# Ordering the reuse of the output staging tile y between VectorE and the SP store queue

A Trainium2 kernel in raw Bass, reviewed for correctness before it was run.

## The reference

~~~python
import numpy as np
import jax
import jax.numpy as jnp
def _softmax(x, axis=-1):
    return jax.nn.softmax(x, axis=axis)
def _gelu(x):
    return jax.nn.gelu(x, approximate=True)
def _silu(x):
    return jax.nn.silu(x)
def _sigmoid(x):
    return jax.nn.sigmoid(x)
def _layernorm(x, axis=-1, eps=1e-05):
    m = jnp.mean(x, axis=axis, keepdims=True)
    v = jnp.var(x, axis=axis, keepdims=True)
    return (x - m) / jnp.sqrt(v + eps)
def _scatter_add(tgt, idx, src, axis=0):
    return tgt.at[idx].add(src)
def _segment_sum(src, seg, n):
    return jax.ops.segment_sum(src, seg, n)
kernel_name = 'mk_adaln_ffn_d1_seqx_r4_23ee62'
def setup_inputs(seed: int=0):
    np.random.seed(seed)
    _w = jnp.asarray
    def _rec_inputs():
        import jax
        import jax.numpy as jnp
        _rk = jax.random.key(seed)
        x = -0.0003929 + 0.9999 * jax.random.normal(jax.random.fold_in(_rk, 1), (2, 1024, 256), jnp.float32)
        _lenS = 1024 - jax.random.randint(jax.random.fold_in(_rk, 7), (2,), 0, max(1, 1024 // 4) + 1, jnp.int32)
        _lenS2 = 1024 - jax.random.randint(jax.random.fold_in(_rk, 8), (2,), 0, max(1, 1024 // 4) + 1, jnp.int32)
        cond_256 = -0.0209273 + 1.04763 * jax.random.normal(jax.random.fold_in(_rk, 11), (2, 64), jnp.float32)
        return (x, cond_256)
    x, cond_256 = _rec_inputs()
    def _L0_cond_setup():
        import jax, jax.numpy as jnp
        import numpy as np
        EPS = 1e-08
        def hamilton(q1, q2):
            w1, x1, y1, z1 = (q1[..., i, :] for i in range(4))
            w2, x2, y2, z2 = (q2[..., i, :] for i in range(4))
            w = w1 * w2 - x1 * x2 - y1 * y2 - z1 * z2
            x = w1 * x2 + x1 * w2 + y1 * z2 - z1 * y2
            y = w1 * y2 - x1 * z2 + y1 * w2 + z1 * x2
            z = w1 * z2 + x1 * y2 - y1 * x2 + z1 * w2
            return jnp.stack([w, x, y, z], axis=-2)
        def _normalize(q):
            return q / jnp.sqrt(jnp.sum(q * q, axis=0, keepdims=True) + EPS)
        key = jax.random.key(seed)
        k1, k2, k3, k4 = jax.random.split(key, 4)
        B, T, d_model = (4, 1024, 256)
        quat_dim = d_model // 4
        x = jax.random.normal(k1, (B, T, d_model), dtype=jnp.float32)
        q_left = jax.random.normal(k2, (4, quat_dim), dtype=jnp.float32)
        q_right = jax.random.normal(k3, (4, quat_dim), dtype=jnp.float32)
        spectral_gate = jax.random.uniform(k4, (1, 1, 1, quat_dim), dtype=jnp.float32)
        return {'x': x, 'q_left': q_left, 'q_right': q_right, 'spectral_gate': spectral_gate}
    _L0_cond_all = _L0_cond_setup()
    _L0_cond_in = {k: v for k, v in _L0_cond_all.items() if k in ('q_right', 'spectral_gate')}
    del _L0_cond_all
    def _L0_ffn_setup():
        import jax, jax.numpy as jnp
        import numpy as np
        E = 8
        key = jax.random.key(seed)
        k0, k1, k2, k3 = jax.random.split(key, 4)
        B, S, H, F = (4, 1024, 256, 1024)
        x = jax.random.normal(k0, (B, S, H), jnp.float32)
        Wr = jax.random.normal(k1, (E, H), jnp.float32) * 0.02
        W1 = jax.random.normal(k2, (E, H, F), jnp.float32) * 0.02
        b1 = jnp.zeros((E, F), jnp.float32)
        W2 = jax.random.normal(k3, (E, F, H), jnp.float32) * 0.02
        b2 = jnp.zeros((E, H), jnp.float32)
        return {'x': x, 'Wr': Wr, 'W1': W1, 'b1': b1, 'W2': W2, 'b2': b2}
    _L0_ffn_all = _L0_ffn_setup()
    _L0_ffn_in = {k: v for k, v in _L0_ffn_all.items() if k in ('Wr', 'W1', 'b1', 'W2', 'b2')}
    del _L0_ffn_all
    return {'x': x, 'cond_256': cond_256, 'L0_cond_q_right': _L0_cond_in['q_right'], 'L0_cond_spectral_gate': _L0_cond_in['spectral_gate'], 'L0_ffn_Wr': _L0_ffn_in['Wr'], 'L0_ffn_W1': _L0_ffn_in['W1'], 'L0_ffn_b1': _L0_ffn_in['b1'], 'L0_ffn_W2': _L0_ffn_in['W2'], 'L0_ffn_b2': _L0_ffn_in['b2']}
def reference(x, cond_256, L0_cond_q_right, L0_cond_spectral_gate, L0_ffn_Wr, L0_ffn_W1, L0_ffn_b1, L0_ffn_W2, L0_ffn_b2):
    import jax
    import jax.numpy as jnp
    def _L0_cond_ref(x, q_left, q_right, spectral_gate):
        import jax, jax.numpy as jnp
        import numpy as np
        EPS = 1e-08
        def hamilton(q1, q2):
            w1, x1, y1, z1 = (q1[..., i, :] for i in range(4))
            w2, x2, y2, z2 = (q2[..., i, :] for i in range(4))
            w = w1 * w2 - x1 * x2 - y1 * y2 - z1 * z2
            x = w1 * x2 + x1 * w2 + y1 * z2 - z1 * y2
            y = w1 * y2 - x1 * z2 + y1 * w2 + z1 * x2
            z = w1 * z2 + x1 * y2 - y1 * x2 + z1 * w2
            return jnp.stack([w, x, y, z], axis=-2)
        def _normalize(q):
            return q / jnp.sqrt(jnp.sum(q * q, axis=0, keepdims=True) + EPS)
        B, T, d_model = x.shape
        quat_dim = d_model // 4
        x_quat = x.reshape(B, T, 4, quat_dim)
        x_spectral = jnp.fft.fft(x_quat, axis=1)
        x_filtered = jnp.fft.ifft(x_spectral * spectral_gate, axis=1).real.astype(x.dtype)
        q_left_n = _normalize(q_left)
        q_right_n = _normalize(q_right)
        conj_sign = jnp.array([1.0, -1.0, -1.0, -1.0], dtype=x.dtype)[:, None]
        q_right_conj = q_right_n * conj_sign
        x_right = hamilton(x_filtered, q_right_conj)
        x_rotated = hamilton(q_left_n, x_right)
        return x_rotated.reshape(B, T, d_model)
    def _L0_ffn_ref(x, Wr, W1, b1, W2, b2):
        import jax, jax.numpy as jnp
        import numpy as np
        E = 8
        B, S, H = x.shape
        xf = x.reshape(-1, H)
        probs = jax.nn.softmax(xf @ Wr.T, axis=-1)
        eid = E - 1
        h = jax.nn.gelu(xf @ W1[eid] + b1[eid], approximate=False)
        y = (h @ W2[eid] + b2[eid]) * probs[:, eid:eid + 1]
        return y.reshape(B, S, H)
    x = x + _L0_ffn_ref(_L0_cond_ref(x, cond_256, L0_cond_q_right, L0_cond_spectral_gate), L0_ffn_Wr, L0_ffn_W1, L0_ffn_b1, L0_ffn_W2, L0_ffn_b2)
    return x
_drawn_inputs = setup_inputs
def setup_inputs(seed=0):
    import zlib
    import numpy as np
    out = dict(_drawn_inputs(seed))
    spreads = {'L0_ffn_b1': (0.0, 0.8), 'L0_ffn_b2': (0.0, 0.613)}
    factors = {'cond_256': 4.916,
     'L0_cond_q_right': 4.464,
     'L0_cond_spectral_gate': 7.619,
     'L0_ffn_Wr': 8.0,
     'L0_ffn_W1': 4.579,
     'L0_ffn_W2': 4.243}
    for name, (base, spread) in spreads.items():
        noise = np.random.default_rng([zlib.crc32(name.encode()), seed]).standard_normal(out[name].shape)
        drawn = base * np.exp(spread * noise) if base else spread * noise
        out[name] = jnp.asarray(drawn.astype(out[name].dtype))
    for name, factor in factors.items():
        out[name] = (out[name] * factor).astype(out[name].dtype)
    return out
~~~

## The kernel before

This version failed with a data race:

~~~text
RaceCondition: Single-core race (core 0)
WRITE(y) without proper synchronization with prior op READ(y) that updates stored to 48, but this WRITE only waited on stored >= 32. The prior op is SDMA packets on HWDGE queue of SP (qSPDynamicHW) engines 0,1,2,3,4,5,6,7,8,9,10,11,12,13,14,15 (#9 on engine 0).
Prior Instruction I-76 :  SP DMACopy out=[dt.float32@out_set:R[SP_tmp_74][[1024, 128], [1, 1024]], R64[SP_bcreg1_lo:SP_bcreg1_hi]] in=[dt.float32@y_set:[[1024, 128], [1, 1024]], R64[SP_bcreg1_lo:SP_bcreg1_hi]] queue=qSPDynamicHW mode=Copy oob_is_err=True cce_op=AluOpType.bypass single_packet=False ant_dge_precooked=True  update:S[stored]+=16
Current Instruction I-424 : DVE TensorScalarPtr wait:S[rest_ready]>=4 out=[dt.float32@y_set:[[1024, 128], [1, 256]]] in=[dt.float32@acc0_set:[[512, 128], [1, 256]], dt.float32@prob_set:[[4, 128], [1, 1]], dt.float32@rest_set:[[1024, 128], [1, 256]]] op0=AluOpType.mult reverse0=False op1=AluOpType.add reverse1=False apply_transpose=False is_tensor_scalar_addr=False is_scalar_tensor_tensor=True is_tensor_tensor_scan=False negate_second_output=False  update:S[y_ready]++1
~~~

~~~python
from contextlib import ExitStack
import numpy as np
import concourse.bass as bass
from concourse import mybir
F32 = mybir.dt.float32
F32R = mybir.dt.float32r
ALU = mybir.AluOpType
ACT = mybir.ActivationFunctionType
AX = mybir.AxisListType
P = 128
EPS = 1e-8
def lane_selection(n_quat):
    w, x, y, z = 2, 3, 4, 5
    B = [[(w, 1), (x, 1), (y, 1), (z, 1)],
         [(x, -1), (w, 1), (z, -1), (y, 1)],
         [(y, -1), (z, 1), (w, 1), (x, -1)],
         [(z, -1), (y, -1), (x, 1), (w, 1)]]
    J = [[0, -1, -1, -1], [1, 0, -1, 1], [1, 1, 0, -1], [1, -1, 1, 0]]
    sel = np.zeros((14, 16 + 7), np.float32)
    for half in range(2):
        for ko in range(2):
            o = 2 * ko + half
            for c in range(n_quat):
                row, sign = B[o][c]
                sel[7 * half + row, 4 * ko + c] += sign
                for k in range(4):
                    row, sign = B[k][c]
                    sel[7 * half + row, 8 + 4 * ko + c] += J[o][k] * sign
        for r in range(7):
            sel[7 * half + r, 16 + r] = 1
    return sel
def adaln_ffn(nc, x, cond, q_right, gate, Wr, W1, b1, W2, b2, sel, out):
    n_batch, n_seq, C = x.shape
    n_experts, _, F = W1.shape
    E7 = n_experts - 1
    LANES = C // 4
    BLOCK = 512
    N_BLOCKS = n_batch * n_seq // BLOCK
    TT = BLOCK // P
    KC = C // P
    FT = F // P
    SLOTS = 4
    LAG = 2
    TAIL = LAG + 1
    NE = n_experts
    CHUNKS = [(0, NE + 2 * P), (NE + 2 * P, 3 * P), (NE + 5 * P, 3 * P)]
    assert C == 2 * P and CHUNKS[-1][0] + CHUNKS[-1][1] == NE + F and FT % SLOTS == 0
    x_blocks = x.rearrange("a (b p j) c -> (a b) p j c", p=P, j=TT)
    out_blocks = out.rearrange("a (b p j) c -> (a b) p j c", p=P, j=TT)
    with ExitStack() as ctx:
        def sb(name, shape, dt=F32):
            return ctx.enter_context(nc.sbuf_tensor(name, shape, dt))
        def sem(name):
            return ctx.enter_context(nc.semaphore(name))
        ident = sb("ident", [P, P])
        lane_eye = sb("lane_eye", [P, LANES])
        q_rows = sb("q_rows", [14, P])
        sel_sb = sb("sel_sb", [14, 23])
        coef = sb("coef", [P, 23])
        squares = sb("squares", [P, 6])
        norms = sb("norms", [P, 2])
        inv_norms = sb("inv_norms", [P, 2])
        minus_half = sb("minus_half", [P, 2])
        vJB = sb("vJB", [P, 8])
        M_raw = sb("M_raw", [P, 8])
        M_lane = sb("M_lane", [P, 8])
        R = sb("R", [P, 2 * 4, LANES])
        small_rows = sb("small_rows", [FT, C + P])
        w_cat = sb("w_cat", [P, KC, NE + F])
        b1_cols = sb("b1_cols", [P, FT])
        b2_all = sb("b2_all", [P, C])
        w2 = sb("w2", [P, FT, C])
        w1_hi = sb("w1_hi", [P, KC, F], F32R)
        w1_lo = sb("w1_lo", [P, KC, F], F32R)
        wr_hi_lo = sb("wr_hi_lo", [P, KC, 2 * NE], F32R)
        w2_hi = sb("w2_hi", [P, FT, C], F32R)
        w2_lo = sb("w2_lo", [P, FT, C], F32R)
        x_in = sb("x_in", [P, TT, C])
        xT_hi = sb("xT_hi", [P, KC, BLOCK], F32R)
        xT_lo = sb("xT_lo", [P, KC, BLOCK], F32R)
        h_all = sb("h_all", [P, SLOTS, BLOCK])
        h_hi = sb("h_hi", [P, SLOTS, BLOCK], F32R)
        h_lo = sb("h_lo", [P, SLOTS, BLOCK], F32R)
        logitsT = sb("logitsT", [2 * NE, BLOCK])
        logits = sb("logits", [P, TT, NE])
        logit_max = sb("logit_max", [P, TT])
        shifted = sb("shifted", [P, TT, NE])
        e_const = sb("e_const", [P, 1])
        exps = sb("exps", [P, TT, NE])
        exp_sum = sb("exp_sum", [P, TT])
        inv_sum = sb("inv_sum", [P, TT])
        prob = sb("prob", [P, TT])
        prob_b2 = sb("prob_b2", [P, TT, C])
        rest = sb("rest", [P, TT, C])
        y = sb("y", [P, TT, C])
        acc = [ctx.enter_context(nc.psum_tensor(f"acc{i}", [P, 512], F32)) for i in range(2)]
        pre = [ctx.enter_context(nc.psum_tensor(f"pre{i}", [P, 512], F32)) for i in range(2)]
        xT_ps = [ctx.enter_context(nc.psum_tensor(f"xT_ps{i}", [P, 512], F32)) for i in range(2)]
        lT_ps = ctx.enter_context(nc.psum_tensor("lT_ps", [2 * NE, BLOCK], F32))
        small_ps = ctx.enter_context(nc.psum_tensor("small_ps", [P, 512], F32))
        coef_ps = small_ps[:, 0:23]
        wrT_ps = small_ps[:, 32:32 + KC * NE].rearrange("p (k e) -> p k e", k=KC)
        b1_ps = small_ps[:, 64:64 + FT]
        logits_ps = small_ps[:, 128:128 + TT * 2 * NE].rearrange("p (j e) -> p j e", j=TT)
        fold_banks = [acc, pre, acc]
        q_zeroed = sem("q_zeroed")
        q_loaded = sem("q_loaded")
        small_loaded = sem("small_loaded")
        w1_loaded = [sem(f"w1_loaded{i}") for i in range(len(CHUNKS))]
        x_loaded = sem("x_loaded")
        w2_loaded = sem("w2_loaded")
        b2_loaded = sem("b2_loaded")
        stored = sem("stored")
        zeroed = sem("zeroed")
        ident_ready = sem("ident_ready")
        consts_ready = sem("consts_ready")
        inv_norms_ready = sem("inv_norms_ready")
        w2_hi_ready = sem("w2_hi_ready")
        w2_lo_ready = sem("w2_lo_ready")
        coef_done = sem("coef_done")
        small_transposed = sem("small_transposed")
        small_copied = sem("small_copied")
        step = sem("step")
        norms_ready = sem("norms_ready")
        R_ready = sem("R_ready")
        folded = sem("folded")
        fold_hi_ready = sem("fold_hi_ready")
        fold_lo_ready = sem("fold_lo_ready")
        xT_done = sem("xT_done")
        xT_hi_ready = sem("xT_hi_ready")
        xT_lo_ready = sem("xT_lo_ready")
        logitsT_done = sem("logitsT_done")
        logitsT_copied = sem("logitsT_copied")
        logits_done = sem("logits_done")
        logits_summed = sem("logits_summed")
        max_ready = sem("max_ready")
        shifted_ready = sem("shifted_ready")
        exps_ready = sem("exps_ready")
        sum_ready = sem("sum_ready")
        inv_sum_ready = sem("inv_sum_ready")
        prob_ready = sem("prob_ready")
        prob_b2_ready = sem("prob_b2_ready")
        rest_ready = sem("rest_ready")
        pre_done = sem("pre_done")
        h_hi_ready = sem("h_hi_ready")
        h_ready = sem("h_ready")
        h_lo_ready = sem("h_lo_ready")
        acc_done = sem("acc_done")
        y_ready = sem("y_ready")
        block = ctx.enter_context(nc.Block())
        def chunk_cols(i):
            start, n = CHUNKS[i]
            skip = NE if i == 0 else 0
            return start + skip - NE, n - skip, skip
        @block.sync
        def _(sp):
            def load_w1(i):
                at, n, _ = chunk_cols(i)
                sp.dma_start(w_cat[:, :, NE + at:NE + at + n],
                             W1[E7, :, at:at + n].rearrange("(k p) f -> p k f", p=P)).then_inc(w1_loaded[i], 16)
            sp.dma_start(x_in[:, :, :], x_blocks[0]).then_inc(x_loaded, 16)
            for i in range(len(CHUNKS)):
                load_w1(i)
            with sp.Fori(1, N_BLOCKS) as b:
                sp.wait_ge(rest_ready, b)
                sp.dma_start(x_in[:, :, :], x_blocks[b]).then_inc(x_loaded, 16)
                sp.wait_ge(y_ready, TT * b)
                sp.dma_start(out_blocks[b - 1], y[:, :, :]).then_inc(stored, 16)
            sp.wait_ge(y_ready, TT * N_BLOCKS)
            sp.dma_start(out_blocks[N_BLOCKS - 1], y[:, :, :]).then_inc(stored, 16)
            sp.wait_ge(stored, 16 * N_BLOCKS)
        @block.gpsimd
        def _(pool):
            nc.gpsimd.memset(ident[:, :], 0.0).then_inc(zeroed, 1)
            pool.wait_ge(zeroed, 1)
            nc.gpsimd.affine_select(out=ident[:, :], in_=ident[:, :], compare_op=ALU.not_equal, fill=1.0,
                                    base=0, pattern=[[-1, P]], channel_multiplier=1).then_inc(ident_ready, 1)
            pool.wait_ge(ident_ready, 1)
            nc.gpsimd.memset(minus_half[:, :], -0.5).then_inc(consts_ready, 1)
            nc.gpsimd.memset(e_const[:, :], float(np.e)).then_inc(consts_ready, 1)
            nc.gpsimd.tensor_tensor(lane_eye[:, :], ident[:, 0:LANES], ident[:, LANES:2 * LANES],
                                    ALU.add).then_inc(consts_ready, 1)
            pool.wait_ge(consts_ready, 3)
            pool.wait_ge(norms_ready, 1)
            nc.gpsimd.tensor_tensor(inv_norms[:, :], norms[:, :], minus_half[:, :], ALU.pow).then_inc(inv_norms_ready, 1)
            for i in range(2):
                half = slice(i * FT // 2, (i + 1) * FT // 2)
                pool.wait_ge(w2_hi_ready, i + 1)
                nc.gpsimd.tensor_tensor(w2_lo[:, half, :], w2[:, half, :], w2_hi[:, half, :].bitcast(F32),
                                        ALU.subtract).then_inc(w2_lo_ready, 1)
            def softmax_and_rest(b):
                pool.wait_ge(max_ready, b + 1)
                nc.gpsimd.tensor_tensor(shifted[:, :, :], logits[:, :, :],
                                        logit_max[:, :].unsqueeze(2).to_broadcast([P, TT, NE]),
                                        ALU.subtract).then_inc(shifted_ready, 1)
                pool.wait_ge(shifted_ready, b + 1)
                nc.gpsimd.tensor_tensor(exps[:, :, :], e_const[:, :].unsqueeze(2).to_broadcast([P, TT, NE]),
                                        shifted[:, :, :], ALU.pow).then_inc(exps_ready, 1)
                pool.wait_ge(prob_ready, b + 1)
                if isinstance(b, int):
                    pool.wait_ge(b2_loaded, 16)
                nc.gpsimd.tensor_tensor(prob_b2[:, :, :], b2_all[:, :].unsqueeze(1).to_broadcast([P, TT, C]),
                                        prob[:, :].unsqueeze(2).to_broadcast([P, TT, C]),
                                        ALU.mult).then_inc(prob_b2_ready, 1)
                pool.wait_ge(prob_b2_ready, b + 1)
                if not isinstance(b, int):
                    pool.wait_ge(y_ready, TT * b)
                pool.wait_ge(x_loaded, 16 * b + 16)
                nc.gpsimd.tensor_tensor(rest[:, :, :], prob_b2[:, :, :], x_in[:, :, :], ALU.add).then_inc(rest_ready, 1)
            softmax_and_rest(0)
            with pool.Fori(1, N_BLOCKS) as b:
                softmax_and_rest(b)
        @block.scalar
        def _(act):
            act.wait_ge(q_zeroed, 1)
            for half in range(2):
                lanes = slice(half * LANES, (half + 1) * LANES)
                at = 7 * half
                act.dma_start(q_rows[at:at + 2, lanes], cond).then_inc(q_loaded, 16)
                act.dma_start(q_rows[at + 2:at + 6, lanes], q_right).then_inc(q_loaded, 16)
                act.dma_start(q_rows[at + 6:at + 7, lanes], gate[0, 0]).then_inc(q_loaded, 16)
            act.dma_start(sel_sb[:, :], sel).then_inc(q_loaded, 16)
            act.dma_start(small_rows[:, 0:C], Wr).then_inc(small_loaded, 16)
            act.dma_start(small_rows[:, C:C + P], b1[E7].rearrange("(t p) -> t p", p=P)).then_inc(small_loaded, 16)
            act.dma_start(w2[:, :, :], W2[E7].rearrange("(t p) c -> p t c", p=P)).then_inc(w2_loaded, 16)
            act.dma_start(b2_all[:, :], b2[E7:E7 + 1, :].to_broadcast([P, C])).then_inc(b2_loaded, 16)
            def split_x(b):
                for k in range(KC):
                    act.wait_ge(xT_done, KC * b + k + 1)
                    if k == 0 and not isinstance(b, int):
                        act.wait_ge(pre_done, FT * b)
                    nc.scalar.activation(xT_hi[:, k, :], xT_ps[k][:, :], ACT.Copy).then_inc(xT_hi_ready, 1)
            def hidden(b):
                act.wait_ge(logitsT_done, b + 1)
                if not isinstance(b, int):
                    act.wait_ge(logits_done, b)
                nc.scalar.activation(logitsT[:, :], lT_ps[:, :], ACT.Copy).then_inc(logitsT_copied, 1)
                for f in range(FT):
                    act.wait_ge(pre_done, FT * b + f + 1)
                    if not (isinstance(b, int) and f < SLOTS):
                        act.wait_ge(acc_done, FT * b + f + 1 - SLOTS)
                    s = f % SLOTS
                    nc.scalar.activation(h_hi[:, s, :], pre[f % 2][:, :], ACT.Gelu,
                                         bias=b1_cols[:, f:f + 1]).then_inc(h_hi_ready, 1)
                    nc.scalar.activation(h_all[:, s, :], pre[f % 2][:, :], ACT.Gelu,
                                         bias=b1_cols[:, f:f + 1]).then_inc(h_ready, 1)
            split_x(0)
            for i in range(len(CHUNKS)):
                at, n, skip = chunk_cols(i)
                for k in range(KC):
                    act.wait_ge(folded, KC * i + k + 1)
                    if i == 0:
                        nc.scalar.activation(wr_hi_lo[:, k, 0:NE], fold_banks[i][k][:, 0:NE],
                                             ACT.Copy).then_inc(fold_hi_ready, 1)
                    nc.scalar.activation(w1_hi[:, k, at:at + n], fold_banks[i][k][:, skip:skip + n],
                                         ACT.Copy).then_inc(fold_hi_ready, 1)
            act.wait_ge(small_copied, 2)
            hidden(0)
            with act.Fori(1, N_BLOCKS) as b:
                split_x(b)
                hidden(b)
        @block.vector
        def _(dve):
            nc.vector.memset(q_rows[:, :], 0.0).then_inc(q_zeroed, 1)
            dve.wait_ge(small_transposed, 1)
            nc.vector.tensor_copy(w_cat[:, :, 0:NE], wrT_ps).then_inc(small_copied, 1)
            nc.vector.tensor_copy(b1_cols[:, :], b1_ps).then_inc(small_copied, 1)
            chain = [0]
            def link(instruction):
                chain[0] += 1
                instruction.then_inc(step, 1)
                dve.wait_ge(step, chain[0])
            dve.wait_ge(coef_done, 1)
            link(nc.vector.tensor_copy(coef[:, :], coef_ps))
            a, v, g = coef[:, 16:17], coef[:, 17:18], coef[:, 22:23]
            link(nc.vector.tensor_tensor(squares[:, :], coef[:, 16:22], coef[:, 16:22], ALU.mult))
            nc.vector.tensor_reduce(norms[:, 0:1], squares[:, 0:2], AX.X, ALU.add)
            link(nc.vector.tensor_reduce(norms[:, 1:2], squares[:, 2:6], AX.X, ALU.add))
            nc.vector.tensor_scalar(norms[:, :], norms[:, :], EPS, None, ALU.add).then_inc(norms_ready, 1)
            link(nc.vector.tensor_scalar(vJB[:, :], coef[:, 8:16], v, None, ALU.mult))
            link(nc.vector.scalar_tensor_tensor(out=M_raw[:, :], in0=coef[:, 0:8], scalar=a, in1=vJB[:, :],
                                                op0=ALU.mult, op1=ALU.add))
            dve.wait_ge(inv_norms_ready, 1)
            link(nc.vector.tensor_scalar(M_lane[:, :], M_raw[:, :], g, inv_norms[:, 0:1], ALU.mult, ALU.mult))
            dve.wait_ge(consts_ready, 3)
            nc.vector.scalar_tensor_tensor(
                out=R[:, :, :], in0=lane_eye[:, :].unsqueeze(1).to_broadcast([P, 8, LANES]),
                scalar=inv_norms[:, 1:2], in1=M_lane[:, :].unsqueeze(2).to_broadcast([P, 8, LANES]),
                op0=ALU.mult, op1=ALU.mult).then_inc(R_ready, 1)
            def split_x(b):
                for k in range(KC):
                    dve.wait_ge(xT_hi_ready, KC * b + k + 1)
                    nc.vector.tensor_tensor(xT_lo[:, k, :], xT_ps[k][:, :], xT_hi[:, k, :].bitcast(F32),
                                            ALU.subtract).then_inc(xT_lo_ready, 1)
            def finish(b):
                dve.wait_ge(acc_done, FT * b)
                dve.wait_ge(rest_ready, b)
                if not isinstance(b, int):
                    dve.wait_ge(stored, 16 * b - 16)
                for j in range(TT):
                    nc.vector.scalar_tensor_tensor(
                        out=y[:, j, :], in0=acc[j // 2][:, (j % 2) * C:(j % 2 + 1) * C],
                        scalar=prob[:, j:j + 1], in1=rest[:, j, :], op0=ALU.mult, op1=ALU.add).then_inc(y_ready, 1)
            def low_hidden(b, f):
                s = f % SLOTS
                dve.wait_ge(h_ready, FT * b + f + 1)
                nc.vector.tensor_tensor(h_lo[:, s, :], h_all[:, s, :], h_hi[:, s, :].bitcast(F32),
                                        ALU.subtract).then_inc(h_lo_ready, 1)
            def hidden_and_softmax(b):
                low_hidden(b, 0)
                dve.wait_ge(logits_done, b + 1)
                nc.vector.tensor_reduce(logits[:, :, :], logits_ps.rearrange("p j (h e) -> p j e h", h=2),
                                        AX.X, ALU.add).then_inc(logits_summed, 1)
                dve.wait_ge(logits_summed, b + 1)
                nc.vector.tensor_reduce(logit_max[:, :], logits[:, :, :], AX.X, ALU.max).then_inc(max_ready, 1)
                for f in range(1, 5):
                    low_hidden(b, f)
                dve.wait_ge(exps_ready, b + 1)
                nc.vector.tensor_reduce(exp_sum[:, :], exps[:, :, :], AX.X, ALU.add).then_inc(sum_ready, 1)
                dve.wait_ge(sum_ready, b + 1)
                nc.vector.reciprocal(inv_sum[:, :], exp_sum[:, :]).then_inc(inv_sum_ready, 1)
                dve.wait_ge(inv_sum_ready, b + 1)
                nc.vector.tensor_tensor(prob[:, :], exps[:, :, E7], inv_sum[:, :], ALU.mult).then_inc(prob_ready, 1)
                for f in range(5, FT):
                    low_hidden(b, f)
            split_x(0)
            n_hi = 0
            for i in range(len(CHUNKS)):
                at, n, skip = chunk_cols(i)
                for k in range(KC):
                    n_hi += 2 if i == 0 else 1
                    dve.wait_ge(fold_hi_ready, n_hi)
                    if i == 0:
                        nc.vector.tensor_tensor(wr_hi_lo[:, k, NE:2 * NE], fold_banks[i][k][:, 0:NE],
                                                wr_hi_lo[:, k, 0:NE].bitcast(F32), ALU.subtract).then_inc(fold_lo_ready, 1)
                    nc.vector.tensor_tensor(w1_lo[:, k, at:at + n], fold_banks[i][k][:, skip:skip + n],
                                            w1_hi[:, k, at:at + n].bitcast(F32), ALU.subtract).then_inc(fold_lo_ready, 1)
            dve.wait_ge(w2_loaded, 16)
            for i in range(2):
                half = slice(i * FT // 2, (i + 1) * FT // 2)
                nc.vector.tensor_copy(w2_hi[:, half, :], w2[:, half, :]).then_inc(w2_hi_ready, 1)
            hidden_and_softmax(0)
            with dve.Fori(1, N_BLOCKS) as b:
                split_x(b)
                finish(b)
                hidden_and_softmax(b)
            finish(N_BLOCKS)
        @block.tensor
        def _(pe):
            pe.wait_ge(ident_ready, 1)
            pe.wait_ge(small_loaded, 32)
            for k in range(KC):
                nc.tensor.transpose(wrT_ps[:, k, :], small_rows[:, k * P:(k + 1) * P], ident[0:NE, 0:NE])
            nc.tensor.transpose(b1_ps, small_rows[:, C:C + P], ident[0:FT, 0:FT]).then_inc(small_transposed, 1)
            pe.wait_ge(q_loaded, 7 * 16)
            pe.wait_ge(small_copied, 2)
            nc.tensor.matmul(coef_ps, q_rows[:, :], sel_sb[:, :], start=True, stop=True).then_inc(coef_done, 1)
            def transpose_x(b):
                pe.wait_ge(x_loaded, 16 * b + 16)
                for k in range(KC):
                    if not isinstance(b, int):
                        pe.wait_ge(xT_lo_ready, KC * b)
                    for j in range(TT):
                        last = nc.tensor.transpose(xT_ps[k][:, j * P:(j + 1) * P],
                                                   x_in[:, j, k * P:(k + 1) * P], ident[:, :])
                    last.then_inc(xT_done, 1)
            def fold(i):
                start, n = CHUNKS[i]
                pe.wait_ge(w1_loaded[i], 16)
                if i == 2:
                    pe.wait_ge(fold_lo_ready, 2 * KC)
                for kc in range(KC):
                    for ko in range(KC):
                        last = nc.tensor.matmul(fold_banks[i][kc][:, 0:n],
                                                R[:, 4 * ko + 2 * kc:4 * ko + 2 * kc + 2, :],
                                                w_cat[:, ko, start:start + n], start=(ko == 0), stop=(ko == KC - 1))
                    last.then_inc(folded, 1)
            def router(b):
                if isinstance(b, int):
                    pe.wait_ge(fold_lo_ready, 2 * KC)
                else:
                    pe.wait_ge(logitsT_copied, b)
                for k in range(KC):
                    pe.wait_ge(xT_hi_ready, KC * b + k + 1)
                    nc.tensor.matmul(lT_ps[:, :], wr_hi_lo[:, k, :], xT_hi[:, k, :], start=(k == 0), stop=False)
                for k in range(KC):
                    pe.wait_ge(xT_lo_ready, KC * b + k + 1)
                    last = nc.tensor.matmul(lT_ps[:, :], wr_hi_lo[:, k, :], xT_lo[:, k, :], start=False,
                                            stop=(k == KC - 1))
                last.then_inc(logitsT_done, 1)
            def wait_for_logits(b):
                pe.wait_ge(logitsT_copied, b + 1)
                if not isinstance(b, int):
                    pe.wait_ge(logits_summed, b)
            def transpose_logits(b):
                for j in range(TT):
                    last = nc.tensor.transpose(logits_ps[:, j, :], logitsT[:, j * P:(j + 1) * P],
                                               ident[0:2 * NE, 0:2 * NE])
                last.then_inc(logits_done, 1)
            def first_product(b, f):
                bank = pre[f % 2]
                cols = slice(f * P, (f + 1) * P)
                if not (isinstance(b, int) and f < 2):
                    pe.wait_ge(h_ready, FT * b + f - 1)
                for n, (w, xT) in enumerate(((w1_hi, xT_hi), (w1_hi, xT_lo), (w1_lo, xT_hi))):
                    for k in range(KC):
                        last = nc.tensor.matmul(bank[:, :], w[:, k, cols], xT[:, k, :],
                                                start=(n == 0 and k == 0), stop=(n == 2 and k == KC - 1))
                last.then_inc(pre_done, 1)
            def second_product(b, f):
                s = f % SLOTS
                if f == 0 and not isinstance(b, int):
                    pe.wait_ge(y_ready, TT * b)
                pe.wait_ge(h_hi_ready, FT * b + f + 1)
                for j in range(TT):
                    half = acc[j // 2][:, (j % 2) * C:(j % 2 + 1) * C]
                    for n, w in enumerate((w2_hi, w2_lo)):
                        nc.tensor.matmul(half, h_hi[:, s, j * P:(j + 1) * P], w[:, f, :],
                                         start=(f == 0 and j % 2 == 0 and n == 0), stop=False, skip_group_check=True)
                pe.wait_ge(h_lo_ready, FT * b + f + 1)
                for j in range(TT):
                    half = acc[j // 2][:, (j % 2) * C:(j % 2 + 1) * C]
                    last = nc.tensor.matmul(half, h_lo[:, s, j * P:(j + 1) * P], w2_hi[:, f, :], start=False,
                                            stop=(f == FT - 1), skip_group_check=True)
                last.then_inc(acc_done, 1)
            def products(b):
                for f in range(FT):
                    if f == 1:
                        wait_for_logits(b)
                    first_product(b, f)
                    if f == 1:
                        transpose_logits(b)
                    if f >= LAG and f - LAG < FT - TAIL:
                        if isinstance(b, int) and f == LAG:
                            pe.wait_ge(w2_lo_ready, 2)
                        second_product(b, f - LAG)
            transpose_x(0)
            pe.wait_ge(R_ready, 1)
            pe.wait_ge(small_copied, 1)
            for i in range(len(CHUNKS)):
                fold(i)
            router(0)
            pe.wait_ge(fold_lo_ready, KC * (len(CHUNKS) + 1))
            products(0)
            with pe.Fori(1, N_BLOCKS) as b:
                transpose_x(b)
                for f in range(FT - TAIL, FT):
                    second_product(b - 1, f)
                router(b)
                products(b)
            for f in range(FT - TAIL, FT):
                second_product(N_BLOCKS - 1, f)
_INS = ["x", "cond_256", "L0_cond_q_right", "L0_cond_spectral_gate", "L0_ffn_Wr", "L0_ffn_W1", "L0_ffn_b1",
        "L0_ffn_W2", "L0_ffn_b2"]
def kernel(**inputs):
    import concourse.bacc as _bacc
    from concourse.bass_utils import run_bass_kernel_spmd as _run
    nc = _bacc.Bacc("TRN2", target_bir_lowering=False, num_devices=1)
    arrays, args = {}, []
    for name in _INS:
        arrays[f"in_{name}"] = np.ascontiguousarray(inputs[name])
    arrays["lane_selection"] = lane_selection(4)
    for name, a in arrays.items():
        args.append(nc.dram_tensor(name, a.shape, mybir.dt.from_np(a.dtype), kind="ExternalInput").ap())
    out = nc.dram_tensor("out", inputs["x"].shape, F32, kind="ExternalOutput").ap()
    adaln_ffn(nc, *args, out)
    r = _run(nc, [arrays], core_ids=[0])
    return r.results[0]["out"]
~~~

## The change

The kernel folds the quaternion rotation and the spectral gate into the FFN and router weights, then streams four blocks of 512 tokens through router, GELU FFN and residual, with raw semaphores between the engines. The change makes every rewrite of the single-buffered tile `y` wait for the store that last read it, the final block after the loop included. `stored` begins with one increment from a small VectorE memset of `y`, so one expression, `16 * (b - 1) + 1`, serves the first trip, the later trips and the peeled call. The closing wait on SP counts the extra increment.

~~~diff
--- before.py
+++ after.py
@@ -167,9 +167,9 @@
                 sp.wait_ge(y_ready, TT * b)
                 sp.dma_start(out_blocks[b - 1], y[:, :, :]).then_inc(stored, 16)
             sp.wait_ge(y_ready, TT * N_BLOCKS)
             sp.dma_start(out_blocks[N_BLOCKS - 1], y[:, :, :]).then_inc(stored, 16)
-            sp.wait_ge(stored, 16 * N_BLOCKS)
+            sp.wait_ge(stored, 16 * N_BLOCKS + 1)
         @block.gpsimd
         def _(pool):
             nc.gpsimd.memset(ident[:, :], 0.0).then_inc(zeroed, 1)
             pool.wait_ge(zeroed, 1)
@@ -261,8 +261,9 @@
                 hidden(b)
         @block.vector
         def _(dve):
             nc.vector.memset(q_rows[:, :], 0.0).then_inc(q_zeroed, 1)
+            nc.vector.memset(y[:, 0, 0:1], 0.0).then_inc(stored, 1)
             dve.wait_ge(small_transposed, 1)
             nc.vector.tensor_copy(w_cat[:, :, 0:NE], wrT_ps).then_inc(small_copied, 1)
             nc.vector.tensor_copy(b1_cols[:, :], b1_ps).then_inc(small_copied, 1)
             chain = [0]
@@ -294,10 +295,9 @@
                                             ALU.subtract).then_inc(xT_lo_ready, 1)
             def finish(b):
                 dve.wait_ge(acc_done, FT * b)
                 dve.wait_ge(rest_ready, b)
-                if not isinstance(b, int):
-                    dve.wait_ge(stored, 16 * b - 16)
+                dve.wait_ge(stored, 16 * (b - 1) + 1)
                 for j in range(TT):
                     nc.vector.scalar_tensor_tensor(
                         out=y[:, j, :], in0=acc[j // 2][:, (j % 2) * C:(j % 2 + 1) * C],
                         scalar=prob[:, j:j + 1], in1=rest[:, j, :], op0=ALU.mult, op1=ALU.add).then_inc(y_ready, 1)
~~~

## The check

The check is the build for the chip, then a run in the instruction-level simulator with its race detector on. The run must end, and the outputs must be finite and agree with the reference within bounds. The ways it can end:

A. it passes
B. a data race: two accesses to the same memory (SBUF, PSUM or DRAM) that nothing orders, a PSUM bank conflict among them
C. a semaphore race: a wait that different increments can meet, or an increment or clear that is not ordered with a wait and can change what the wait sees
D. deadlock or hang: instructions wait on each other for ever, whether the build finds the cycle, the simulator stops, or the run times out
E. NaN or inf turns up in an output or on the way
F. wrong values: finite, but they differ from the reference by more than the check allows
G. a read of memory that was never written or still holds another tile's data, or an access out of bounds
H. the build refuses the kernel: no space, an operand or instruction that the hardware rules do not allow, or a check of the builder such as low-precision accumulation
I. the chip stops the program with an error

## The review, before the run

N_BLOCKS = 2·1024/512 = 4, TT = 4, FT = 8. The loops run b = 1..3, and `finish(4)` follows the VectorE loop.

**Tile `y` and `stored` (the changed area).** VectorE writes `y` in `finish`, and SP's store DMA reads it. In the earlier version `finish(N_BLOCKS)` received a Python int and skipped the wait, so the third store (32→48) was unordered with the last write. Now `dve.wait_ge(stored, 16 * (b - 1) + 1)` always runs.
- The memset takes `stored` to 1. `finish(1)` waits for 1.
- Store of block 0 takes it to 17. `finish(2)` waits for 17.
- Store of block 1 takes it to 33. `finish(3)` waits for 33.
- Store of block 2 takes it to 49. `finish(4)` waits for 49.
- Store of block 3 takes it to 65. SP ends on `16 * N_BLOCKS + 1` = 65.

Each wait equals the full total, so no partial set of the 16 engine increments can satisfy it.

**Can another increment meet a wait early?** Store b+1 is issued only after `sp.wait_ge(y_ready, ...)`. That needs all four writes of `finish`, and those come after the wait for store b. Only one store is therefore in flight at a time.

The memset's +1 precedes every DMA increment: `finish(1)` waits for `stored >= 1`, then raises `y_ready`, then SP issues the first store. The same wait orders the memset of `y[:, 0, 0:1]` before the first real write of those bytes.

**Mixing kinds of increment.** This is the place that deserves the least trust. `stored` takes +1 from VectorE and +16 from DMAs, so it is not 0 at its first DMA use and is waited on at 1, 17, 33, 49 and 65. The Trainium skill's DMA page ("DMA: Bandwidth & Descriptors") advises a dedicated semaphore, zero at first DMA use, with waits at multiples of 16. The arithmetic is exact and the increments are ordered. Only a builder or simulator check that enforces the advice literally would object.

**Deadlock.** `finish(b)` waits for the store of block b−2, which needs only `y_ready >= 4(b-1)` from the preceding `finish` and the x prefetch gated by `rest_ready`. SP, VectorE, GpSimd and PE form no cycle. The old loop already had equivalent waits.

**Other hand-offs.** The old run reached I-424, the last `finish`, so the earlier trips had run without a report.
- `acc`: `finish` waits for `acc_done >= 8b`, and PE restarts the bank after `y_ready >= 4b`. Safe.
- `rest`: GpSimd waits for `y_ready >= 4b` before rewriting it. Safe.
- `prob`: written and read on VectorE, ordered through `prob_ready` and `rest_ready`. Safe.
- `x_in`: reloaded after `rest_ready >= b`, which follows the transposes through the logits. Safe.
- h slots: `acc_done` at f+1−4 covers the readers of all three tiles. Safe.

**PSUM accumulation.** In each `acc` bank only j even, f = 0, n = 0 starts. The odd half finds clear bits and overwrites. `lT_ps` and `pre` are single groups.

**Mathematics.**
- The gate is constant over frequency, so FFT and inverse FFT reduce to scaling by `g`.
- `cond` has two rows. Clamped indexing gives (a, v, v, v), which matches `J`, and the left norm uses two squares.
- The `B` signs agree with multiplication by the conjugate, checked row by row.
- `R` has output channels on partitions and input channels on columns, so `fold` gives the effective weight.
- The softmax subtracts the maximum and sums the hi and lo halves.
- `rest` is prob·b2 + x, and the token layout is the same for load and store.

**Numerics.** The hi/lo float32r splits keep three products per FFN matmul. e^shifted through `ALU.pow` costs about 1e-6 relative. Values were never compared in the previous run, so a small doubt stays.

**Build.** The memset is a plain [128, 1] fp32 SBUF write. `16 * (b - 1) + 1` uses the same kind of register expression as `FT * b + f + 1 - SLOTS`.

Chances: A 80%, B 3%, C 6%, D 2%, E 1%, F 4%, G 1%, H 3%, I 0%.

Forecast: A

## The result

The version passed the check.

## Why

The earlier run decides the main point. It stopped at I-424, a VectorE write of `y` that waits `rest_ready>=4`, so it belongs to `finish(4)`. That write had only `stored >= 32` behind it, while SP's third store of `y` raises `stored` to 48. The peeled call passed an int, and `if not isinstance(b, int)` skipped its wait.

**The rewrite of `y`.** `dve.wait_ge(stored, 16 * (b - 1) + 1)` now runs in all four calls and asks for 1, 17, 33 and 49. The memset gives 1, and the four stores then give 17, 33, 49 and 65. Each write of `y` in `finish` after the first block's therefore waits for the whole store of the block before it. The before and after versions differ only here and in the memset and the final wait, so the pass ties the repair to these lines.

**No other increment can fill the count.** SP issues the store of block b−1 behind `sp.wait_ge(y_ready, TT * b)`. Those four increments come from `finish(b)`, after its own wait on the previous store. One store is in flight at a time, and each threshold equals the full total at that point.

**The memset.** `nc.vector.memset(y[:, 0, 0:1], 0.0).then_inc(stored, 1)` overlaps the first real write of `y`. `finish(1)` waits for 1, which only the memset can supply, because the first store needs `y_ready >= 4`. The +1 therefore comes before every DMA increment.

**Slips that the offset invites (not run).** With the memset in place, `16 * (b - 1)` would let `finish(2)` go at 16. That is 1 plus 15 of the first store's 16 engine increments, so one engine could still be reading `y`. Leaving SP's last wait at `16 * N_BLOCKS` would allow it to pass at 64 of 65, with one engine of the last store outstanding.

**No new cycle.** In code order, VectorE waits in `finish(b)` and then raises `y_ready`; SP waits on `y_ready` and then stores. `finish(b)` needs the store of block b−2, whose `y_ready` came from `finish(b-1)`. The chain goes back to the memset. SP's next x load sits ahead of that store and needs `rest_ready`, which the earlier `finish` already required.

**The rest of the kernel.** The earlier run raised no report before its last `finish`, and the changed lines leave `acc`, `rest`, `prob` and the h slots alone. For example, PE restarts `acc` behind `pe.wait_ge(y_ready, TT * b)`. The pass also shows that the outputs agree with the reference within bounds, which the stopped run shown above had not established.

**Not settled.** Nothing shown says whether the memset was needed. Dropping the `isinstance` guard alone would give waits of 0, 16, 32 and 48, which look sufficient by count, but that was not run. The size of the numerical margin is not shown.

## On a chip

The Trainium skill's page "DMA: Bandwidth & Descriptors" says to dedicate one semaphore to DMA, that it must be 0 at its first DMA use, and to wait for multiples of 16; `stored` is already 1 at its first DMA use and is waited on at 1, 17, 33, 49 and 65, so the kernel departs from that rule. The count is exact by the code, but no chip run is shown, so it stays open whether the offset matters there. The chip's accuracy for `ACT.Gelu`, `ALU.pow` and the float32r products is likewise not shown.

## The review in hindsight

The review was right. The deciding step was listing the waits beside the running total of `stored` for all four calls of `finish`, including the peeled one, and then checking that only one store is in flight. That showed the reported race closed and ruled out a wait met by the wrong increments.

It named the mixed +1 and +16 increments as the place to trust least and gave letter C its largest share of the doubt. The check raised no objection to the mix.

One flaw is real. The figure of about 1e-6 relative for e^shifted through `ALU.pow` rests on nothing shown. The pass supports only that the total error stayed within bounds.

## What to carry to other kernels

When a loop body is reused for a peeled call, check, for every wait guarded by the kind of its index, whether the peeled call needs it too; here the one skipped after the loop was the race, while the peeled calls for block 0 skip theirs with no earlier block to wait for. When a semaphore gains an offset, list the total after each increment beside each wait, the final wait included, and note that on a DMA semaphore the offset departs from the rule of 0 at first DMA use, which the simulator's pass does not settle for the chip. With DMA completions that count up to 16, a threshold one below the full total can pass while one engine's share is outstanding.
